# A change to a kernel

A Trainium2 kernel in raw Bass. Each change is traced through the code before it is run; then its result is given, and at the end why.

## The inputs

From the reference program:

~~~python
kernel_name = 'mk_adaln_ffn_d1_seqx_r4_10e621'
~~~

The reference program's inputs, by name, type and shape:

~~~text
x: float32 [8, 256, 1024]
itok_B_1_14: int32 [8]
L0_cond_weight: float32 [16, 1024, 1024]
L0_ffn_gamma: float32 [1024]
L0_ffn_beta: float32 [1024]
L0_ffn_w1: float32 [1024, 1024]
L0_ffn_b1: float32 [1024]
L0_ffn_w3: float32 [1024, 1024]
L0_ffn_b3: float32 [1024]
~~~

## The kernel

This version passes the check below. Parts that the changes do not touch are left out, as marked.

~~~python
from contextlib import ExitStack
import concourse.bass as bass
from concourse import mybir
F32 = mybir.dt.float32
F32R = mybir.dt.float32r
BF16 = mybir.dt.bfloat16
I16 = mybir.dt.int16
I32 = mybir.dt.int32
ALU = mybir.AluOpType
ACT = mybir.ActivationFunctionType
AX_X = mybir.AxisListType.X
P = 128
BLK = 32
BANK = 512
# ... lines 15 to 18 left out
def adaln_ffn_kernel(nc, x, ids, weight, gamma, beta, w1, b1, w3, b3, out):
    B, S, D = x.shape
    N_ADAPTERS = weight.shape[0]
    TT = S // P
    KH = D // BANK
    CH = 2
# ... lines 25 to 31 left out
    JX = D // NQ
    JQ = JX // CH
    KB = BANK // BLK
    SB = S // BLK
# ... lines 36 to 42 stand in the diff
    LAST = B - 1
    assert (TT, KH, UNITS, CP) == (2, 2, 4, 2) and CB * S == CU * BANK and B == 8
    with ExitStack() as ctx:
        def sb(name, shape, dtype):
            return ctx.enter_context(nc.sbuf_tensor(name, shape, dtype))
# ... lines 48 to 57 left out
        x_lo = sb("x_lo", [P, CB, S], F32R)
        x_res = sb("x_res", [P, TT, D], F32)
        y = sb("y", [P, TT, D], F32)
        h_r = sb("h_r", [P, TT, D], F32)
        a = sb("a", [P, TT, D], F32)
        o = sb("o", [P, TT, D], F32)
        q_t = sb("q_t", [P, TT, CB, P], BF16)
# ... lines 65 to 71 stand in the diff
        magic = sb("magic", [P, 1], F32)
        minus_half = sb("minus_half", [P, TT], F32)
        minus_one = sb("minus_one", [P, TT], F32)
        eps = sb("eps", [P, TT], F32)
        act_warm = sb("act_warm", [P, 1], F32)
        ids_sb = sb("ids_sb", [1, B], I32)
        stats = sb("stats", [P, TT, KH, 6], F32)
# ... lines 79 to 81 left out
        rstd = sb("rstd", [P, TT], F32)
        shift = sb("shift", [P, TT], F32)
        h_max, h_scale, h_inv = (sb(n, [P, 2 * TT], F32) for n in ("h_max", "h_scale", "h_inv"))
        g_max, g_scale, g_inv = (sb(n, [P, 2 * TT], F32) for n in ("g_max", "g_scale", "g_inv"))
        g_half_max = sb("g_half_max", [P, KH], F32)
        wq_max, wq_scale, wq_inv = (sb(n, [P, PREP], F32) for n in ("wq_max", "wq_scale", "wq_inv"))
        x_first = o
# ... lines 89 to 96 stand in the diff
        q_last = w_nat[:, 1].rearrange("p k j -> p (k j)").bitcast(BF16).rearrange(
            "p (n t c k) -> p n t c k", n=2, t=TT, k=P)
        x_last = x_nat[:].rearrange("p sb j -> p (sb j)").rearrange("p (t d) -> p t d", d=D)
        o_last = x_t_rows
        a_ps = psum("a_ps", [P, TT, BANK])
        f_ps = psum("f_ps", [P, KH, BANK])
        t_ps = psum("t_ps", [P, NK, CP, BANK])
# ... lines 104 to 110 left out
        first_loaded = [sem(f"first_loaded{j}") for j in range(len(FIRST))]
        w_loaded = [sem(f"w_loaded{s}") for s in range(2)]
        prep_loaded = [sem(f"prep_loaded{i}") for i in range(PREP)]
# ... lines 114 to 118 left out
        rows_ready = sem("rows_ready")
        first_transposed = sem("first_transposed")
# ... lines 121 to 130 left out
        y_copied = sem("y_copied")
        y_stats = sem("y_stats")
# ... lines 133 to 138 left out
        gamma_done = sem("gamma_done")
        h_ready = sem("h_ready")
# ... lines 141 to 143 left out
        h_rounded = sem("h_rounded")
# ... lines 145 to 147 left out
        ffn1_scaled = sem("ffn1_scaled")
# ... lines 149 to 157 left out
        ffn2_scaled = sem("ffn2_scaled")
# ... lines 159 to 162 left out
        wq_scale_ready = sem("wq_scale_ready")
        wq_inv_ready = sem("wq_inv_ready")
        wq_rounded = sem("wq_rounded")
        wq_transposed = sem("wq_transposed")
        wq_ready = sem("wq_ready")
        scale_row_done = sem("scale_row_done")
        scale_row_ready = sem("scale_row_ready")
# ... lines 170 to 174 left out
        last_half_gelu = sem("last_half_gelu")
        g_half_max_ready = sem("g_half_max_ready")
# ... lines 177 to 182 stand in the diff
            if u % CH == CH - 1 and k == NK - 1:
                eng.wait_ge(y_done, UNITS * b + TT * (u // CH) + TT)
            else:
                eng.wait_ge(w_used, (PIECES - KH) * b + (CH * NK - 1) * (u // CH) + NK * (u % CH) + k + 1)
        def blocks_of(k):
            return slice(CP * k, CP * (k + 1))
        def half_of(half):
            return slice(half * BANK, (half + 1) * BANK)
        def first_step(j):
            item, k = FIRST[j]
            banks = (t_ps[:, 0], t_ps[:, 1], f_ps[:])[FIRST_BUF[j]]
# ... lines 194 to 198 left out
        def first_piece(item, k):
            return FIRST.index((item, k))
        block = ctx.enter_context(nc.Block())
        @block.sync
        def _(sp):
            def load_unit(b, u):
                adapter = sp.value_load(ids_sb[0:1, bass.ds(b, 1)], min_val=0, max_val=N_ADAPTERS - 1)
                if isinstance(b, int) and b == 1 and u < 2:
                    sp.wait_ge(first_transposed, first_piece(1 + u, NK - 1) + 1)
                else:
                    sp.wait_ge(w_transposed, piece_no(b, u - 2, NK - 1) + 1)
                kh, ch = divmod(u, CH)
# ... lines 211 to 216 left out
            def load_x(b):
                if not (isinstance(b, int) and b == 1):
                    sp.wait_ge(x_transposed, b - 1)
                for q in range(NQ):
                    src = x[bass.ds(b, 1), :, q * JX:(q + 1) * JX]
                    sp.dma_start(x_nat[BLK * q:BLK * (q + 1)], src.rearrange("o (sb s) j -> s (o sb) j", s=BLK)
# ... lines 223 to 229 stand in the diff
                sp.dma_start(x_res[:], src).then_inc(x_res_loaded, 16)
            def load_first_x():
                for half in range(CH):
                    cols = half_of(half)
                    sp.dma_start(x_first[:, :, cols], x[0, :, cols].rearrange("(t p) j -> p t j", p=P)
                                 ).then_inc(first_loaded[first_piece(0, half)], 16)
            def load_first_unit(u):
                adapter = sp.value_load(ids_sb[0:1, 0:1], min_val=0, max_val=N_ADAPTERS - 1)
                kh, ch = divmod(u, CH)
                for k in range(NK):
                    width = BANK // NK
                    j0 = ch * BANK + k * width
                    src = weight[bass.ds(adapter, 1), kh * BANK:(kh + 1) * BANK, j0:j0 + width]
                    sp.dma_start(w_first[u][:, :, k * width:(k + 1) * width],
                                 src.rearrange("o (rb p) j -> p (o rb) j", p=P)
# ... lines 245 to 258 stand in the diff
                sp.wait_ge(out_ready, TT * b + t + 1)
                dst = out[bass.ds(b, 1), t * P:(t + 1) * P, :].rearrange("o p d -> (o p) d")
                sp.dma_start(dst, o[:, t, :]).then_inc(stored[t], 16)
# ... lines 262 to 271 left out
            sp.dma_start(ids_sb[:], ids.rearrange("(o n) -> o n", o=1)).then_inc(ids_loaded, 16)
            load_first_x()
            sp.wait_ge(ids_loaded, 16)
            load_first_unit(0)
            load_first_unit(1)
            for k, src in enumerate((gamma, beta, b1, b3)):
                sp.dma_start(rows_1[k], src.rearrange("(o n) -> o n", o=1)).then_inc(rows_loaded, 16)
            load_first_unit(2)
            load_first_unit(3)
            load_prep(range(0, 4))
            load_x(1)
# ... lines 283 to 299 stand in the diff
            load_unit(3, 1)
            store(0, 1)
            load_residual(1)
            load_unit(3, 2)
            load_x(4)
            load_unit(3, 3)
            with sp.Fori(3, LAST - 1) as p:
                period(p)
            period(LAST - 1)
            sp.wait_ge(x_transposed, LAST)
            sp.dma_start(x_last, x[LAST].rearrange("(t p) d -> p t d", p=P)).then_inc(x_last_loaded, 16)
# ... lines 311 to 315 left out
            for t in range(TT):
                for half in range(KH):
                    sp.wait_ge(last_out_ready, KH * t + half + 1)
                    sp.dma_start(out[LAST, t * P:(t + 1) * P, half_of(half)], o_last[:, t, half_of(half)]
                                 ).then_inc(last_stored, 16)
            for t in range(TT):
                sp.wait_ge(stored[t], 16 * LAST)
            sp.wait_ge(last_stored, 16 * TT * KH)
        @block.gpsimd
        def _(pool):
            def normalisers(n, tiles):
                mean, variance = (mean_var[:, tiles, k:k + 1].rearrange("p t o -> p (t o)") for k in (0, 1))
                pool.tensor_tensor(var_eps[:, tiles], variance, eps[:, tiles], ALU.add).then_inc(var_eps_ready, 1)
                pool.tensor_tensor(minus_mean[:, tiles], mean, minus_one[:, tiles], ALU.mult).then_inc(minus_mean_ready, 1)
                pool.wait_ge(var_eps_ready, n + 1)
                pool.tensor_tensor(rstd[:, tiles], var_eps[:, tiles], minus_half[:, tiles], ALU.pow).then_inc(rstd_ready, 1)
                pool.wait_ge(minus_mean_ready, n + 1)
                pool.wait_ge(rstd_ready, n + 1)
                pool.tensor_tensor(shift[:, tiles], minus_mean[:, tiles], rstd[:, tiles], ALU.mult).then_inc(shift_ready, 1)
            def normalisers_of(b):
                pool.wait_ge(mean_var_ready, TT * (b + 1))
                wait_past(pool, normed, TT * b)
                normalisers(b, slice(0, TT))
# ... lines 339 to 347 stand in the diff
                pool.wait_ge(scale_row_ready, 2)
                pool.tensor_tensor(o[:, t, :], o[:, t, :], w_scale_row[:, 1, :], ALU.mult).then_inc(out_scaled, 1)
                pool.wait_ge(out_scaled, n)
                pool.wait_ge(x_b3_ready, n)
                pool.tensor_tensor(o[:, t, :], o[:, t, :], x_res[:, t, :], ALU.add).then_inc(out_ready, 1)
            def residual(f):
                pool.wait_ge(x_res_loaded, 16 * (f + 1))
                for t in range(TT):
                    pool.tensor_tensor(x_res[:, t, :], x_res[:, t, :], b3_row, ALU.add).then_inc(x_b3_ready, 1)
            def add_b1(f, t):
                pool.wait_ge(ffn1_scaled, KH * (TT * f + t + 1))
                pool.tensor_tensor(a[:, t, :], a[:, t, :], b1_row, ALU.add).then_inc(ffn1_biased, 1)
            def low_x(b, ch):
                half = slice(CU * ch, CU * (ch + 1))
# ... lines 362 to 370 stand in the diff
                add_b1(p - 2, 1)
                for t in range(TT):
                    scale_and_shift(p - 1, t)
                for t in range(TT):
                    finish(p - 2, t)
                low_x(p + 1, 0)
# ... lines 377 to 382 left out
            pool.memset(magic[:], MAGIC).then_inc(consts_ready, 1)
# ... lines 384 to 390 left out
                                   pattern=[[-1, P]], channel_multiplier=1).then_inc(consts_ready, 1)
            pool.wait_ge(consts_ready, CONSTS)
# ... lines 393 to 419 stand in the diff
            low_x(3, 1)
            with pool.Fori(3, LAST) as p:
# ... lines 422 to 424 left out
            for t in range(TT):
                scale_and_shift(f, t)
# ... lines 427 to 436 left out
            pool.wait_ge(ffn1_scaled, KH * (TT * LAST + 1))
            pool.tensor_tensor(a_last[:, 0], a_last[:, 0], b1_row, ALU.add).then_inc(ffn1_biased, 1)
            pool.wait_ge(x_last_loaded, 16)
            for t in range(TT):
                pool.tensor_tensor(x_last[:, t], x_last[:, t], b3_row, ALU.add).then_inc(x_b3_ready, 1)
            for t in range(TT):
                n = TT * f + t + 1
                pool.wait_ge(ffn2_scaled, n)
                pool.tensor_tensor(o[:, t, :], o[:, t, :], w_scale_row[:, 1, :], ALU.mult).then_inc(out_scaled, 1)
                pool.wait_ge(out_scaled, n)
                pool.tensor_tensor(o[:, t, :], o[:, t, :], x_res[:, t, :], ALU.add).then_inc(out_ready, 1)
        @block.scalar
        def _(act):
            def split_first(j):
                banks, hi, _ = first_step(j)
                act.wait_ge(first_transposed, j + 1)
                act.activation(hi, banks, ACT.Copy).then_inc(first_hi_ready, 1)
            def split_w(b, u, k):
                act.wait_ge(w_transposed, piece_no(b, u, k) + 1)
                wait_piece_used(act, b - 1, u, k)
                act.activation(w_hi[:, u, blocks_of(k)], t_ps[:, k], ACT.Copy).then_inc(w_hi_ready, 1)
            def split_x(b, ch):
                half = slice(CU * ch, CU * (ch + 1))
                act.wait_ge(x_transposed, b)
                wait_piece_used(act, b - 1, CH + ch, NK - 1)
                act.activation(x_hi[:, half], x_t[:, half], ACT.Copy).then_inc(x_hi_ready, 1)
# ... lines 463 to 478 stand in the diff
                act.activation(q_t[:, t], transposed(f_ps[:, 0], I16), ACT.Copy).then_inc(h_t_ready, 1)
            def gelu(f, t):
                act.wait_ge(ffn1_biased, TT * f + t + 1)
                act.activation(a[:, t, :], a[:, t, :], ACT.Gelu).then_inc(g_ready, 1)
            def round_g(f, t):
                act.wait_ge(g_inv_ready, TT * f + t + 1)
                act.activation(a[:, t, :], a[:, t, :], ACT.Identity, scale=g_inv[:, t:t + 1], bias=magic[:]
                               ).then_inc(g_rounded, 1)
# ... lines 487 to 496 stand in the diff
                    act.wait_ge(wq_transposed, i + 1)
                    rows_of_tile = slice((i % RT) * P, (i % RT + 1) * P)
                    act.activation(w_q[i // RT][:, :, rows_of_tile], transposed(f_ps[:, i % 2], I16), ACT.Copy
                                   ).then_inc(wq_ready, 1)
            def take_scale_row(n):
                act.wait_ge(scale_row_done, n + 1)
                act.activation(w_scale_row[:, n, :].rearrange("p (h k) -> p h k", k=BANK), f_ps[:], ACT.Copy
                               ).then_inc(scale_row_ready, 1)
            def period(p, units):
# ... lines 506 to 508 left out
                split_w(*u0, 0)
                take_g(p - 2, 0)
# ... lines 511 to 524 stand in the diff
                split_x(p + 1, 0)
                split_w(*u3, 0)
                split_w(*u3, 1)
                take_h(p - 1, 1)
                gelu(p - 1, 0)
                copy_y(p, 1)
                round_g(p - 1, 0)
                split_x(p + 1, 1)
            def both(b, u):
                for k in range(NK):
                    split_w(b, u, k)
            def last_period():
                f = LAST - 1
                def copy_last(t, kh):
                    banks = (a_ps[:, kh], t_ps[:, 1, kh])[t]
                    act.wait_ge(y_done, UNITS * LAST + KH * t + kh + 1)
                    act.wait_ge(h_rounded, TT * f + t + 1)
                    act.activation(y[:, t, half_of(kh)], banks, ACT.Copy).then_inc(y_copied, 1)
                normalise(f, 0)
                normalise(f, 1)
                split_w(LAST, 3, 0)
                take_g(f - 1, 0)
# ... lines 547 to 559 stand in the diff
                act.wait_ge(h_transposed, TT * f + 2)
                act.activation(q_t[:, 1], transposed(a_ps[:, 0], I16), ACT.Copy).then_inc(h_t_ready, 1)
                act.wait_ge(h_transposed, TT * LAST + 1)
                act.activation(q_last[:, 0, 0], transposed(t_ps[:, 0, 0], I16), ACT.Copy).then_inc(h_t_ready, 1)
                gelu(f, 0)
                round_g(f, 0)
                gelu(f, 1)
                act.wait_ge(h_transposed, TT * LAST + 2)
                act.activation(q_last[:, 0, 1], transposed(t_ps[:, 1, 0], I16), ACT.Copy).then_inc(h_t_ready, 1)
# ... lines 569 to 573 left out
                act.activation(q_t[:, 1], transposed(a_ps[:, 0], I16), ACT.Copy).then_inc(g_t_ready, 1)
                act.wait_ge(g_inv_ready, TT * LAST + 1)
                act.activation(a_last[:, 0], a_last[:, 0], ACT.Identity, scale=g_inv[:, TT:TT + 1], bias=magic[:]
                               ).then_inc(g_rounded, 1)
                for half in range(KH):
# ... lines 579 to 649 stand in the diff
            with act.Fori(3, LAST) as p:
                period(p, ((p, 2), (p, 3), (p + 1, 0), (p + 1, 1)))
# ... lines 652 to 654 left out
        def _(dve):
            def low_first(j):
                banks, hi, lo = first_step(j)
                dve.wait_ge(first_hi_ready, j + 1)
                dve.tensor_tensor(lo, banks, hi.bitcast(F32), ALU.subtract).then_inc(first_lo_ready, 1)
            def transpose_w(b, u, k):
                n = piece_no(b, u, k)
                dve.wait_ge(w_loaded[u % 2], 16 * NQ * (2 * (b - 1) + u // 2 + 1))
                if isinstance(b, int) and n < NK:
                    dve.wait_ge(first_lo_ready, len(FIRST))
# ... lines 665 to 669 left out
            def low_w(b, u, k):
                dve.wait_ge(w_hi_ready, piece_no(b, u, k) + 1)
                dve.tensor_tensor(w_lo[:, u, blocks_of(k)], t_ps[:, k], w_hi[:, u, blocks_of(k)].bitcast(F32),
                                  ALU.subtract).then_inc(w_lo_ready, 1)
            def transpose_x(b):
                dve.wait_ge(x_loaded, 16 * NQ * b)
                if isinstance(b, int) and b == 1:
                    dve.wait_ge(rows_ready, 4)
                else:
                    dve.wait_ge(x_lo_ready, CH * (b - 1))
                dve.transpose(x_t[:].rearrange("p c (sb s) -> p sb c s", s=BLK),
                              x_nat[:].rearrange("p sb (c r) -> p sb c r", r=BLK)).then_inc(x_transposed, 1)
            def statistics(b, kh):
                for t in range(TT):
# ... lines 684 to 690 stand in the diff
                wait_past(dve, shift_ready, b)
                for t in range(TT):
                    dve.bn_aggr(mean_var[:, t, :], stats[:, t].rearrange("p h s -> p (h s)")
                                ).then_inc(mean_var_ready, 1)
            def scales(maximum, scale, inverse, n, max_n, max_ready, scale_ready, inv_ready):
                dve.wait_ge(max_ready, max_n)
                dve.tensor_scalar(scale, maximum, 1.0 / QMAX, SMIN, ALU.mult, ALU.max).then_inc(scale_ready, 1)
                dve.wait_ge(scale_ready, n)
# ... lines 699 to 705 stand in the diff
                       h_max_ready, h_scale_ready, h_inv_ready)
            def scales_g(f, t, src, col):
                dve.wait_ge(g_ready, TT * f + t + 1)
                dve.tensor_reduce(g_max[:, col:col + 1], src, AX_X, ALU.max, apply_absolute_value=True
                                  ).then_inc(g_max_ready, 1)
                n = TT * f + t + 1
                scales(g_max[:, col:col + 1], g_scale[:, col:col + 1], g_inv[:, col:col + 1], n, n,
                       g_max_ready, g_scale_ready, g_inv_ready)
            def max_prep(tiles):
                for i in tiles:
                    dve.wait_ge(prep_loaded[i], 16)
                    dve.tensor_reduce(wq_max[:, i:i + 1], prep_slot[i], AX_X, ALU.max, apply_absolute_value=True
                                      ).then_inc(wq_max_ready, 1)
            def scales_prep(part):
                tiles = PARTS[part]
                columns = slice(tiles[0], tiles[-1] + 1)
                scales(wq_max[:, columns], wq_scale[:, columns], wq_inv[:, columns], part + 1, tiles[-1] + 1,
                       wq_max_ready, wq_scale_ready, wq_inv_ready)
            def rescale1(f, t, ps=f_ps, dst=a, col=None):
                if isinstance(f, int) and f == 0:
                    dve.wait_ge(scale_row_ready, 1)
                col = t if col is None else col
                for half in range(KH):
                    dve.wait_ge(ffn1_done, KH * (TT * f + t) + half + 1)
                    dve.scalar_tensor_tensor(dst[:, t, half_of(half)], ps[:, half, :], h_scale[:, col:col + 1],
                                             w_scale_row[:, 0, half_of(half)], ALU.mult, ALU.mult
                                             ).then_inc(ffn1_scaled, 1)
            def both(step, b, u):
                for k in range(NK):
                    step(b, u, k)
# ... lines 736 to 756 left out
            def last_period():
# ... lines 758 to 765 left out
                def last_h(t):
# ... lines 767 to 777 left out
                    dve.tensor_scalar(h_r[:, t, :], y[:, t, :], h_inv[:, TT + t:TT + t + 1], magic[:], ALU.mult, ALU.add
                                      ).then_inc(h_rounded, 1)
# ... lines 780 to 795 left out
                for half in range(KH):
                    part = a_last[:, 1, half_of(half)]
                    dve.wait_ge(ffn1_done, KH * (TT * LAST + 1) + half + 1)
# ... lines 799 to 802 left out
                    dve.tensor_tensor(part, part, b1_row[:, half_of(half)], ALU.add).then_inc(last_half_biased, 1)
                for half in range(KH):
                    dve.wait_ge(last_half_gelu, half + 1)
                    dve.tensor_reduce(g_half_max[:, half:half + 1], a_last[:, 1, half_of(half)], AX_X, ALU.max,
                                      apply_absolute_value=True).then_inc(g_half_max_ready, 1)
                dve.wait_ge(g_half_max_ready, KH)
# ... lines 809 to 816 left out
                for t in range(TT):
                    dve.wait_ge(x_b3_ready, TT * LAST + t + 1)
                    for half in range(KH):
                        part = o_last[:, t, half_of(half)]
                        dve.wait_ge(ffn2_done, KH * (TT * LAST + t) + half + 1)
# ... lines 822 to 824 left out
                        dve.wait_ge(last_scaled, KH * t + half + 1)
# ... lines 826 to 829 left out
            max_prep((0, 1))
            low_first(6)
            low_first(7)
            max_prep((2, 3))
# ... lines 834 to 890 stand in the diff
                period(p, ((p, 2), (p, 3), (p + 1, 0), (p + 1, 1)))
            both(transpose_w, LAST, 2)
            both(low_w, LAST, 2)
            last_period()
        @block.tensor
        def _(pe):
            def products(u, t, k, ps):
                kh, ch = divmod(u, CH)
# ... lines 899 to 906 left out
            def piece(b, u, k):
                if isinstance(b, int) and b == 0:
                    pe.wait_ge(first_lo_ready, first_piece(1 + u, k) + 1)
                else:
                    pe.wait_ge(w_lo_ready, piece_no(b, u, k) + 1)
                    if u < CH and k == 0:
                        pe.wait_ge(x_lo_ready, CH * (b - 1) + u + 1)
                if u % CH == 0 and k == 0:
                    wait_past(pe, y_copied, UNITS * b + TT * (u // CH))
                for t in range(TT):
                    last = products(u, t, k, a_ps[:, t, :])
                    if u % CH == CH - 1 and k == NK - 1:
                        last.then_inc(y_done, 1)
                    elif t == TT - 1:
                        last.then_inc(w_used, 1)
            def transpose_tile(src, bank, done):
                halves = src.bitcast(BF16).rearrange("p (k two) -> p k two", two=2)[:, :, 0]
                blocks = transposed(bank, BF16)
                for c in range(CB):
                    last = pe.transpose(blocks[:, c, :], halves[:, c * P:(c + 1) * P], ident_16[:])
# ... lines 927 to 936 stand in the diff
                if t == 0:
                    pe.wait_ge(ffn1_scaled, KH * (TT * f + TT))
                else:
                    pe.wait_ge(ffn2_scaled, TT * f + 1)
                transpose_tile(a[:, t, :], f_ps[:, 0], g_transposed)
            def product(q, w, ps, done):
# ... lines 943 to 946 left out
            def ffn1(f, t):
                pe.wait_ge(h_t_ready, TT * f + t + 1)
                if isinstance(f, int) and f == 0 and t == 0:
                    pe.wait_ge(wq_ready, RT)
                product(q_t[:, t], w_q[0], f_ps, ffn1_done)
            def ffn2(f, t):
                pe.wait_ge(g_t_ready, TT * f + t + 1)
                if isinstance(f, int) and f == 0 and t == 0:
                    pe.wait_ge(wq_ready, PREP)
                product(q_t[:, t], w_q[1], f_ps, ffn2_done)
            def transpose_first(j):
                item, k = FIRST[j]
                pe.wait_ge(first_loaded[j], 16)
                banks = first_step(j)[0]
                before = [i for i in range(j) if FIRST_BUF[i] == FIRST_BUF[j]]
                if before:
                    pe.wait_ge(first_lo_ready, before[-1] + 1)
                for n in range(CP):
                    c = CP * k + n
                    for r in range(RB):
                        if item == 0:
                            t = r % TT
                            dst = banks[:, 2 * n + r // TT, t * P:(t + 1) * P]
                            src = x_first[:, t, (2 * c + r // TT) * P:(2 * c + r // TT + 1) * P]
                        else:
                            dst = banks[:, n, r * P:(r + 1) * P]
                            src = w_first[item - 1][:, r, c * P:(c + 1) * P]
                        last = pe.transpose(dst, src, ident[:])
                last.then_inc(first_transposed, 1)
            def prepare(tiles):
                for i in tiles:
# ... lines 978 to 992 stand in the diff
                    dst = f_ps[:, i // RB, (i % RB) * P:(i % RB + 1) * P]
                    last = pe.transpose(dst, column, ident[:])
                last.then_inc(scale_row_done, 1)
            def period(p):
                piece(p, 0, 0)
                transpose_g(p - 2, 0)
                piece(p, 0, 1)
# ... lines 1000 to 1012 left out
            def last_period():
                f = LAST - 1
                def unit(u, t):
# ... lines 1016 to 1018 left out
                    kh, ch = divmod(u, CH)
                    if t == 0 and u == 0:
                        pe.wait_ge(y_copied, UNITS * LAST)
                    ps = (a_ps[:, kh], t_ps[:, 1, kh])[t]
# ... lines 1023 to 1039 left out
                pe.wait_ge(h_rounded, TT * f + 2)
                pe.wait_ge(y_copied, UNITS * LAST + 2)
                transpose_tile(h_r[:, 1, :], a_ps[:, 0], h_transposed)
                pe.wait_ge(h_rounded, TT * LAST + 1)
# ... lines 1044 to 1048 left out
                pe.wait_ge(h_rounded, TT * LAST + 2)
                pe.wait_ge(y_copied, UNITS * LAST + 4)
                transpose_tile(h_r[:, 1, :], t_ps[:, 1, 0], h_transposed)
                pe.wait_ge(g_rounded, TT * f + 1)
                pe.wait_ge(ffn1_scaled, KH * (TT * f + 1))
# ... lines 1054 to 1058 left out
                pe.wait_ge(ffn1_scaled, KH * (TT * f + 2))
                transpose_tile(a[:, 1, :], a_ps[:, 0], g_transposed)
                pe.wait_ge(g_rounded, TT * LAST + 1)
                pe.wait_ge(ffn1_scaled, KH * (TT * LAST + 1))
# ... lines 1063 to 1066 left out
                pe.wait_ge(last_half_scaled, KH)
# ... lines 1068 to 1078 left out
            piece(0, 0, 1)
            transpose_first(5)
            transpose_first(6)
            piece(0, 1, 0)
            transpose_first(7)
# ... lines 1084 to 1124 stand in the diff
            piece(2, 3, 0)
            transpose_h(1, 0)
            piece(2, 3, 1)
            ffn1(1, 0)
            transpose_h(1, 1)
            ffn1(1, 1)
# ... lines 1131 to 1149 left out
~~~

## The check

Each version is built for the chip and then run in the instruction-level simulator with its race detector on. The run must end, and the outputs must be finite and agree with the reference within bounds. A version can fail by a data race, a semaphore race, a deadlock, NaN or inf, wrong values, a read of memory that it has not written, or a refusal by the build. The simulator fills memory that was never written with NaN and refuses most reads of bytes that still belong to an earlier tile.

## Change 1, to the kernel above

~~~diff
--- before.py
+++ after.py
@@ -36,7 +36,7 @@
     RB = BANK // P
     RT = D // P
     PREP = 2 * RT
-    PARTS = (range(0, 4), range(4, 8), range(8, 12), range(12, 14), range(14, 16))
+    PARTS = (range(0, 4), range(4, 8), range(8, 12), range(12, 16))
     FIRST = ((0, 0), (1, 0), (1, 1), (0, 1), (2, 0), (2, 1), (3, 0), (3, 1), (4, 0), (4, 1))
     FIRST_BUF = (0, 1, 2, 0, 1, 2, 0, 1, 0, 1)
     CONSTS = 7
@@ -65,7 +65,7 @@
         w_q = [sb(f"w{n}_q", [P, CB, D], BF16) for n in (1, 3)]
         w_scale_row = sb("w_scale_row", [P, 2, D], F32)
         rows = sb("rows", [P, 4, D], F32)
-        prep_x = sb("prep_x", [P, 2, D], F32)
+        y_first = sb("y_first", [P, TT, D], F32)
         gamma_row, beta_row, b1_row, b3_row = (rows[:, k] for k in range(4))
         ident = sb("ident", [P, P], F32)
         ident_16 = sb("ident_16", [P, P], BF16)
@@ -89,8 +89,8 @@
         w_first = [buf.rearrange("p k j -> p (k j)").rearrange("p (rb j) -> p rb j", j=BANK)
                    for buf in (w_nat[:, 0], w_nat[:, 1], a[:], h_r[:])]
         w3_slots = w_q[1][:].rearrange("p c n -> p (c n)").bitcast(F32).rearrange("p (k n) -> p k n", n=D)
-        prep_slot = ([w3_slots[:, k] for k in range(4)] + [x_res[:, 0], x_res[:, 1], w_scale_row[:, 0], w_scale_row[:, 1]]
-                     + [a[:, 0], a[:, 1], prep_x[:, 0], prep_x[:, 1], x_res[:, 0], o[:, 0], o[:, 1], w_scale_row[:, 1]])
+        prep_slot = ([w3_slots[:, k] for k in range(4)] + [y[:, 0], y[:, 1], w_scale_row[:, 0], w_scale_row[:, 1]]
+                     + [a[:, 0], a[:, 1], x_res[:, 0], x_res[:, 1], o[:, 0], o[:, 1], w_scale_row[:, 1], y_first[:, 0]])
         x_t_rows = x_t[:].rearrange("p c s -> p (c s)").rearrange("p (t d) -> p t d", d=D)
         rows_1 = [y[0:1, 0], y[0:1, 1], x_t_rows[0:1, 0], x_t_rows[0:1, 1]]
         a_last = w_nat[:, 0].rearrange("p k j -> p (k j)").rearrange("p (t d) -> p t d", d=D)
@@ -177,6 +177,8 @@
         def wait_past(eng, semaphore, count):
             if not (isinstance(count, int) and count <= 0):
                 eng.wait_ge(semaphore, count)
+        def rows_of(b):
+            return y_first if isinstance(b, int) and b == 0 else y
         def piece_no(b, u, k):
             return PIECES * (b - 1) + NK * u + k
         def wait_piece_used(eng, b, u, k):
@@ -223,7 +225,7 @@
                                  ).then_inc(x_loaded, 16)
             def load_residual(b):
                 if isinstance(b, int) and b == 0:
-                    sp.wait_ge(wq_transposed, 13)
+                    sp.wait_ge(wq_transposed, 12)
                 else:
                     sp.wait_ge(out_ready, TT * b)
                 src = x[bass.ds(b, 1)].rearrange("o (t p) d -> p (o t) d", p=P)
@@ -245,14 +247,16 @@
                                  ).then_inc(first_loaded[first_piece(1 + u, k)], 16)
             def load_prep(tiles):
                 for i in tiles:
-                    if i == 8:
+                    if i == 4:
+                        sp.wait_ge(rows_ready, 2)
+                    elif i == 8:
                         sp.wait_ge(first_transposed, first_piece(3, 1) + 1)
                     elif i == 12:
-                        sp.wait_ge(wq_transposed, 5)
-                    elif i == 13:
                         sp.wait_ge(first_transposed, first_piece(0, 1) + 1)
+                    elif i == 14:
+                        sp.wait_ge(wq_transposed, RT)
                     elif i == 15:
-                        sp.wait_ge(wq_transposed, RT)
+                        sp.wait_ge(h_rounded, 1)
                     src = (w1, w3)[i // RT][(i % RT) * P:(i % RT + 1) * P, :]
                     sp.dma_start(prep_slot[i], src).then_inc(prep_loaded[i], 16)
             def store(b, t):
@@ -283,17 +287,18 @@
             load_unit(1, 0)
             load_prep(range(4, 8))
             load_unit(1, 1)
-            load_prep(range(8, 12))
+            load_prep(range(8, 10))
             load_unit(1, 2)
+            load_x(2)
+            load_prep(range(10, 14))
             load_unit(1, 3)
-            load_prep(range(12, 15))
-            load_x(2)
-            load_prep(range(15, 16))
+            load_prep(range(14, 15))
             load_unit(2, 0)
             load_unit(2, 1)
+            load_prep(range(15, 16))
+            load_x(3)
             load_residual(0)
             load_unit(2, 2)
-            load_x(3)
             load_unit(2, 3)
             load_unit(3, 0)
             store(0, 0)
@@ -339,9 +344,10 @@
             def scale_and_shift(f, t):
                 n = TT * f + t + 1
                 pool.wait_ge(normed, n)
-                pool.tensor_tensor(y[:, t, :], y[:, t, :], gamma_row, ALU.mult).then_inc(gamma_done, 1)
+                row = rows_of(f)[:, t, :]
+                pool.tensor_tensor(row, row, gamma_row, ALU.mult).then_inc(gamma_done, 1)
                 pool.wait_ge(gamma_done, n)
-                pool.tensor_tensor(y[:, t, :], y[:, t, :], beta_row, ALU.add).then_inc(h_ready, 1)
+                pool.tensor_tensor(row, row, beta_row, ALU.add).then_inc(h_ready, 1)
             def finish(f, t):
                 n = TT * f + t + 1
                 pool.wait_ge(ffn2_scaled, n)
@@ -362,9 +368,9 @@
                 pool.wait_ge(x_hi_ready, CH * (b - 1) + ch + 1)
                 pool.tensor_tensor(x_lo[:, half], x_t[:, half], x_hi[:, half].bitcast(F32), ALU.subtract
                                    ).then_inc(x_lo_ready, 1)
-            def round_prep(part):
+            def round_prep(part, tiles):
                 pool.wait_ge(wq_inv_ready, part + 1)
-                for i in PARTS[part]:
+                for i in tiles:
                     pool.tensor_scalar(prep_slot[i], prep_slot[i], wq_inv[:, i:i + 1], magic[:],
                                        ALU.mult, ALU.add).then_inc(wq_rounded, 1)
             def period(p):
@@ -393,27 +399,26 @@
             pool.wait_ge(rows_loaded, 64)
             for k in range(4):
                 pool.partition_broadcast(rows[:, k], rows_1[k]).then_inc(rows_ready, 1)
-            round_prep(0)
+            round_prep(0, range(0, 4))
             low_x(1, 0)
-            round_prep(1)
+            round_prep(1, range(4, 8))
             low_x(1, 1)
             normalisers_of(0)
             for t in range(TT):
                 scale_and_shift(0, t)
-            round_prep(2)
             low_x(2, 0)
+            low_x(2, 1)
+            round_prep(2, range(8, 12))
+            normalisers_of(1)
             add_b1(0, 0)
-            round_prep(3)
-            normalisers_of(1)
-            low_x(2, 1)
+            scale_and_shift(1, 0)
             add_b1(0, 1)
-            round_prep(4)
-            for t in range(TT):
-                scale_and_shift(1, t)
+            scale_and_shift(1, 1)
+            round_prep(3, range(12, 16))
             residual(0)
+            low_x(3, 0)
             for t in range(TT):
                 finish(0, t)
-            low_x(3, 0)
             add_b1(1, 0)
             residual(1)
             normalisers_of(2)
@@ -463,16 +468,19 @@
             def copy_y(b, kh):
                 for t in range(TT):
                     act.wait_ge(y_done, UNITS * b + TT * kh + t + 1)
-                    wait_past(act, h_rounded, TT * (b - 1) + t + 1)
-                    act.activation(y[:, t, half_of(kh)], a_ps[:, t, :], ACT.Copy).then_inc(y_copied, 1)
+                    if isinstance(b, int) and b == 1:
+                        act.wait_ge(wq_transposed, 6)
+                    else:
+                        wait_past(act, h_rounded, TT * (b - 1) + t + 1)
+                    act.activation(rows_of(b)[:, t, half_of(kh)], a_ps[:, t, :], ACT.Copy).then_inc(y_copied, 1)
             def normalise(b, t):
                 act.wait_ge(shift_ready, b + 1)
-                act.activation(y[:, t, :], y[:, t, :], ACT.Identity, scale=rstd[:, t:t + 1],
+                act.activation(rows_of(b)[:, t, :], rows_of(b)[:, t, :], ACT.Identity, scale=rstd[:, t:t + 1],
                                bias=shift[:, t:t + 1]).then_inc(normed, 1)
             def round_h(f, t):
                 act.wait_ge(h_inv_ready, TT * f + t + 1)
                 wait_past(act, h_transposed, TT * (f - 1) + t + 1)
-                act.activation(h_r[:, t, :], y[:, t, :], ACT.Identity, scale=h_inv[:, t:t + 1], bias=magic[:]
+                act.activation(h_r[:, t, :], rows_of(f)[:, t, :], ACT.Identity, scale=h_inv[:, t:t + 1], bias=magic[:]
                                ).then_inc(h_rounded, 1)
             def take_h(f, t):
                 act.wait_ge(h_transposed, TT * f + t + 1)
@@ -487,10 +495,10 @@
             def take_g(f, t):
                 act.wait_ge(g_transposed, TT * f + t + 1)
                 act.activation(q_t[:, t], transposed(f_ps[:, 0], I16), ACT.Copy).then_inc(g_t_ready, 1)
-            def scale_ffn2(f, t, banks=f_ps):
+            def scale_ffn2(f, t, ps=f_ps):
                 act.wait_ge(ffn2_done, KH * (TT * f + t + 1))
                 wait_past(act, stored[t], 16 * f)
-                act.activation(o[:, t, :].rearrange("p (h k) -> p h k", k=BANK), banks, ACT.Identity,
+                act.activation(o[:, t, :].rearrange("p (h k) -> p h k", k=BANK), ps[:], ACT.Identity,
                                scale=g_scale[:, t:t + 1]).then_inc(ffn2_scaled, 1)
             def take_prep(tiles):
                 for i in tiles:
@@ -511,14 +519,14 @@
                 gelu(p - 2, 1)
                 split_w(*u0, 1)
                 round_g(p - 2, 1)
-                scale_ffn2(p - 2, 0, f_ps[:])
+                scale_ffn2(p - 2, 0)
                 round_h(p - 1, 0)
                 split_w(*u1, 0)
                 take_g(p - 2, 1)
                 split_w(*u1, 1)
                 round_h(p - 1, 1)
                 copy_y(p, 0)
-                scale_ffn2(p - 2, 1, f_ps[:])
+                scale_ffn2(p - 2, 1)
                 split_w(*u2, 0)
                 split_w(*u2, 1)
                 take_h(p - 1, 0)
@@ -547,13 +555,13 @@
                 split_w(LAST, 3, 1)
                 gelu(f - 1, 1)
                 round_g(f - 1, 1)
-                scale_ffn2(f - 1, 0, f_ps[:])
+                scale_ffn2(f - 1, 0)
                 round_h(f, 0)
                 copy_last(0, 0)
                 take_g(f - 1, 1)
                 copy_last(0, 1)
                 round_h(f, 1)
-                scale_ffn2(f - 1, 1, f_ps[:])
+                scale_ffn2(f - 1, 1)
                 copy_last(1, 0)
                 take_h(f, 0)
                 copy_last(1, 1)
@@ -579,71 +587,67 @@
                     part = a_last[:, 1, half_of(half)]
                     act.wait_ge(last_half_biased, half + 1)
                     act.activation(part, part, ACT.Gelu).then_inc(last_half_gelu, 1)
-                scale_ffn2(f, 0, f_ps[:])
+                scale_ffn2(f, 0)
                 act.wait_ge(g_transposed, TT * LAST + 1)
                 act.activation(q_last[:, 1, 0], transposed(t_ps[:, 0, 0], I16), ACT.Copy).then_inc(g_t_ready, 1)
                 act.wait_ge(g_transposed, TT * LAST + 2)
                 act.activation(q_last[:, 1, 1], transposed(t_ps[:, 1, 0], I16), ACT.Copy).then_inc(g_t_ready, 1)
-                scale_ffn2(f, 1, a_ps[:])
+                scale_ffn2(f, 1, a_ps)
             act.wait_ge(consts_ready, CONSTS)
             act.activation(act_warm[:], magic[:], ACT.Gelu).then_inc(act_warmed, 1)
-            for j in range(8):
+            for j in range(len(FIRST)):
                 split_first(j)
-            act.wait_ge(rows_ready, 2)
             copy_y(0, 0)
-            split_first(8)
+            both(1, 0)
             take_prep((0, 1))
-            split_first(9)
+            split_x(1, 0)
             take_prep((2, 3))
-            both(1, 0)
-            split_x(1, 0)
-            take_prep((4, 5))
             copy_y(0, 1)
             split_x(1, 1)
-            take_prep((6, 7))
-            take_scale_row(0)
             both(1, 1)
+            take_prep((4, 5))
             normalise(0, 0)
             normalise(0, 1)
+            take_prep((6, 7))
             both(1, 2)
+            take_scale_row(0)
+            copy_y(1, 0)
+            both(1, 3)
+            split_x(2, 0)
             round_h(0, 0)
-            take_prep((8, 9))
+            take_h(0, 0)
             round_h(0, 1)
-            copy_y(1, 0)
-            take_prep((10, 11))
-            both(1, 3)
-            take_h(0, 0)
-            split_x(2, 0)
             both(2, 0)
+            split_x(2, 1)
             take_h(0, 1)
+            copy_y(1, 1)
             gelu(0, 0)
-            copy_y(1, 1)
-            round_g(0, 0)
-            split_x(2, 1)
+            both(2, 1)
             normalise(1, 0)
             normalise(1, 1)
-            both(2, 1)
+            round_g(0, 0)
+            take_prep((8, 9))
+            gelu(0, 1)
+            take_prep((10, 11))
+            both(2, 2)
+            round_h(1, 0)
             take_prep((12, 13))
-            gelu(0, 1)
+            round_h(1, 1)
+            round_g(0, 1)
+            copy_y(2, 0)
             take_prep((14, 15))
             take_scale_row(1)
             take_g(0, 0)
-            round_g(0, 1)
-            split_w(2, 2, 0)
-            round_h(1, 0)
-            round_h(1, 1)
-            copy_y(2, 0)
-            scale_ffn2(0, 0, f_ps[:])
+            both(2, 3)
+            scale_ffn2(0, 0)
             take_g(0, 1)
-            split_w(2, 2, 1)
-            scale_ffn2(0, 1, f_ps[:])
-            both(2, 3)
+            split_x(3, 0)
+            scale_ffn2(0, 1)
             take_h(1, 0)
-            split_x(3, 0)
             both(3, 0)
-            take_h(1, 1)
             gelu(1, 0)
             copy_y(2, 1)
+            take_h(1, 1)
             round_g(1, 0)
             split_x(3, 1)
             both(3, 1)
@@ -684,7 +688,7 @@
                     dve.wait_ge(y_copied, UNITS * b + TT * kh + t + 1)
                     if kh == 0:
                         wait_past(dve, mean_var_ready, TT * (b - 1) + t + 1)
-                    dve.bn_stats(stats[:, t, kh, :], y[:, t, half_of(kh)]).then_inc(y_stats, 1)
+                    dve.bn_stats(stats[:, t, kh, :], rows_of(b)[:, t, half_of(kh)]).then_inc(y_stats, 1)
             def mean_and_variance(b):
                 dve.wait_ge(consts_ready, CONSTS)
                 dve.wait_ge(y_stats, UNITS * b + UNITS)
@@ -699,7 +703,7 @@
                 dve.reciprocal(inverse, scale).then_inc(inv_ready, 1)
             def scales_h(f, t, col):
                 dve.wait_ge(h_ready, TT * f + t + 1)
-                dve.tensor_reduce(h_max[:, col:col + 1], y[:, t, :], AX_X, ALU.max, apply_absolute_value=True
+                dve.tensor_reduce(h_max[:, col:col + 1], rows_of(f)[:, t, :], AX_X, ALU.max, apply_absolute_value=True
                                   ).then_inc(h_max_ready, 1)
                 n = TT * f + t + 1
                 scales(h_max[:, col:col + 1], h_scale[:, col:col + 1], h_inv[:, col:col + 1], n, n,
@@ -834,57 +838,53 @@
             scales_prep(0)
             low_first(8)
             low_first(9)
-            statistics(0, 0)
             transpose_x(1)
             both(transpose_w, 1, 0)
-            max_prep((4, 5))
+            statistics(0, 0)
             both(low_w, 1, 0)
-            max_prep((6, 7))
+            max_prep(range(4, 8))
             scales_prep(1)
             both(transpose_w, 1, 1)
             statistics(0, 1)
             mean_and_variance(0)
             both(low_w, 1, 1)
             both(transpose_w, 1, 2)
+            both(low_w, 1, 2)
+            transpose_x(2)
+            both(transpose_w, 1, 3)
+            scales_h(0, 0, 0)
+            both(low_w, 1, 3)
+            scales_h(0, 1, 1)
+            statistics(1, 0)
+            both(transpose_w, 2, 0)
             max_prep((8, 9))
-            both(low_w, 1, 2)
-            scales_h(0, 0, 0)
+            both(low_w, 2, 0)
+            rescale1(0, 0)
             max_prep((10, 11))
             scales_prep(2)
-            scales_h(0, 1, 1)
-            both(transpose_w, 1, 3)
-            statistics(1, 0)
-            both(low_w, 1, 3)
-            rescale1(0, 0)
-            transpose_x(2)
-            both(transpose_w, 2, 0)
-            max_prep((12, 13))
-            scales_prep(3)
-            both(low_w, 2, 0)
-            scales_g(0, 0, a[:, 0, :], 0)
-            max_prep((14, 15))
-            scales_prep(4)
+            rescale1(0, 1)
             statistics(1, 1)
             mean_and_variance(1)
-            rescale1(0, 1)
             both(transpose_w, 2, 1)
             both(low_w, 2, 1)
+            scales_g(0, 0, a[:, 0, :], 0)
+            max_prep(range(12, 16))
+            scales_prep(3)
             both(transpose_w, 2, 2)
+            scales_h(1, 0, 0)
+            both(low_w, 2, 2)
             scales_g(0, 1, a[:, 1, :], 1)
-            low_w(2, 2, 0)
-            scales_h(1, 0, 0)
             scales_h(1, 1, 1)
-            low_w(2, 2, 1)
             statistics(2, 0)
             both(transpose_w, 2, 3)
             both(low_w, 2, 3)
             transpose_x(3)
             both(transpose_w, 3, 0)
+            both(low_w, 3, 0)
             rescale1(1, 0)
-            both(low_w, 3, 0)
-            scales_g(1, 0, a[:, 0, :], 0)
             statistics(2, 1)
             mean_and_variance(2)
+            scales_g(1, 0, a[:, 0, :], 0)
             both(transpose_w, 3, 1)
             both(low_w, 3, 1)
             with dve.Fori(3, LAST) as p:
@@ -927,10 +927,12 @@
                 last.then_inc(done, 1)
             def transpose_h(f, t):
                 pe.wait_ge(h_rounded, TT * f + t + 1)
-                if t == 0:
-                    wait_past(pe, ffn2_scaled, TT * f)
+                if t == 1:
+                    pe.wait_ge(ffn1_scaled, KH * (TT * f + 1))
+                elif isinstance(f, int) and f == 0:
+                    pe.wait_ge(scale_row_ready, 1)
                 else:
-                    pe.wait_ge(ffn1_scaled, KH * (TT * f + 1))
+                    pe.wait_ge(ffn2_scaled, TT * f)
                 transpose_tile(h_r[:, t, :], f_ps[:, 0], h_transposed)
             def transpose_g(f, t):
                 pe.wait_ge(g_rounded, TT * f + t + 1)
@@ -978,15 +980,13 @@
                     pe.wait_ge(wq_rounded, i + 1)
                     if i < 2:
                         pe.wait_ge(first_lo_ready, 6)
-                    elif i == RT:
-                        pe.wait_ge(scale_row_ready, 1)
-                    elif i != RT + 1:
+                    elif RT <= i < RT + 2:
+                        pe.wait_ge(ffn1_scaled, KH * TT)
+                    else:
                         pe.wait_ge(wq_ready, i - 1)
-                    if i == 12:
-                        pe.wait_ge(ffn1_scaled, KH * TT)
                     transpose_tile(prep_slot[i], f_ps[:, i % 2], wq_transposed)
             def scale_row(n):
-                pe.wait_ge(wq_scale_ready, (2, len(PARTS))[n])
+                pe.wait_ge(wq_scale_ready, len(PARTS) // 2 * (n + 1))
                 pe.wait_ge(wq_ready, RT * (n + 1))
                 for i in range(RT):
                     column = wq_scale[:, RT * n + i:RT * n + i + 1].broadcast_to([P, P])
@@ -1084,41 +1084,40 @@
             piece(0, 1, 1)
             transpose_first(8)
             piece(0, 2, 0)
-            prepare((0, 1))
             transpose_first(9)
             piece(0, 2, 1)
+            prepare((0, 1))
+            piece(0, 3, 0)
             prepare((2, 3))
-            piece(0, 3, 0)
             piece(0, 3, 1)
+            piece(1, 0, 0)
+            piece(1, 0, 1)
             prepare((4, 5))
-            piece(1, 0, 0)
+            piece(1, 1, 0)
             prepare((6, 7))
-            piece(1, 0, 1)
+            piece(1, 1, 1)
             scale_row(0)
-            piece(1, 1, 0)
-            piece(1, 1, 1)
-            prepare((8, 9))
             piece(1, 2, 0)
-            prepare((10, 11))
             piece(1, 2, 1)
-            pe.wait_ge(wq_ready, 12)
             transpose_h(0, 0)
             piece(1, 3, 0)
             ffn1(0, 0)
             piece(1, 3, 1)
             transpose_h(0, 1)
+            ffn1(0, 1)
             piece(2, 0, 0)
-            ffn1(0, 1)
+            prepare((8, 9))
             piece(2, 0, 1)
+            prepare((10, 11))
+            piece(2, 1, 0)
             prepare((12, 13))
-            piece(2, 1, 0)
+            piece(2, 1, 1)
             prepare((14, 15))
             scale_row(1)
             pe.wait_ge(scale_row_ready, 2)
             transpose_g(0, 0)
-            piece(2, 1, 1)
+            piece(2, 2, 0)
             ffn2(0, 0)
-            piece(2, 2, 0)
             transpose_g(0, 1)
             piece(2, 2, 1)
             ffn2(0, 1)
~~~

### Trace

1. Hunks in order.
- PARTS goes from five parts to four, the last being 12..15.
- `prep_x` [P,2,D] becomes `y_first` [P,TT,D].
- `prep_slot`: 4,5 to `y`; 8,9 stay in `a`; 10,11 to `x_res`; 12,13 to `o`; 14 to `w_scale_row[:, 1]`; 15 to `y_first[:, 0]`.
- `rows_of(b)` is new: `y_first` for b=0, else `y`.
- `load_residual(0)` waits wq_transposed 12. `load_prep` has new waits at 4, 12, 14, 15. The SP order changes.
- Pool: `scale_and_shift` uses rows_of; `round_prep` takes tiles; the prologue is reordered.
- Act: `copy_y(1, .)` waits wq_transposed 6; normalise and round_h use rows_of; `scale_ffn2` takes `ps`; the prologue is reordered.
- DVE: statistics and scales_h use rows_of; the prologue is reordered.
- PE: new waits in `transpose_h`, `prepare` and `scale_row`; `pe.wait_ge(wq_ready, 12)` is gone; the order changes.

2. Space and shapes. TT=2, so `y_first` is as large as `prep_x`. `ps[:]` on `a_ps` or `f_ps` gives [P,2,BANK], as the old callers passed. Both close.

3. Does tile 4 overwrite the gamma row in `y`? rows_1[0] and rows_1[1] sit in `y[0:1, 0]` and `y[0:1, 1]`. SP waits `rows_ready, 2`, raised by the first two broadcasts on Pool. Both of those source rows have been read. `copy_y(0, .)` now writes `y_first`, so its removed rows_ready wait is not needed. Closed.

4. `copy_y(1, .)` overwrites slots 4 and 5. Tile 5 is the sixth `wq_transposed`, and PE matmuls complete in program order by the Trainium skill's TensorE page. `act.wait_ge(wq_transposed, 6)` closes it. For b=2 the wait is h_rounded 3 and 4, the readers of `y` for f=1. Closed.

5. Other slot reuse. Slot 14 reuses slot 7's memory, and `wq_transposed, RT` = 8 covers tile 7. Slots 12 and 13 lie in `x_first`; first_piece(0,1)+1 = 4 covers both x pieces. Slot 15 waits h_rounded 1, which comes after round_h(0,0) has read `y_first[:, 0]`. Residual 0 waits 12, after tiles 10 and 11 in `x_res`. Slots 8 and 9 wait first_transposed 8, covering w_first[2] in `a`. The loads close.

6. Who else writes `a` while tiles 8 and 9 are in it? `rescale1(0, t)` has `dst=a` and writes `dst[:, t, half_of(half)]`. Before the change, PE had `pe.wait_ge(wq_ready, 12)` ahead of transpose_h(0,0), so ffn1(0,0), and rescale1 behind it, came only after tiles 8..11 had been transposed and taken. Now PE runs transpose_h(0,0), piece(1,3,0), ffn1(0,0), piece(1,3,1), transpose_h(0,1), ffn1(0,1), piece(2,0,0), and only then `prepare((8, 9))`.

7. The DVE order is now max_prep((8,9)), low_w(2,0), rescale1(0,0), max_prep((10,11)), scales_prep(2), rescale1(0,1). `rescale1(0, 0)` waits scale_row_ready 1 and ffn1_done 1 and 2, then writes `a[:, 0]`. Part 2's inverses come later on DVE, so `round_prep(2, range(8, 12))`, which waits `wq_inv_ready, 3`, cannot have touched slot 8. Tile 8 of w3 is therefore replaced by FFN1 output before it is rounded.

8. Can the machine get that far, or does it stall first?
- Act reaches take_h(0,0) after both(1,3), split_x(2,0) and round_h(0,0). PE's transpose_h(0,0) waits scale_row_ready 1, raised earlier by take_scale_row(0).
- scale_row(0) needs wq_scale_ready 4//2*1 = 2 and wq_ready 8, both available from parts 0 and 1 and take_prep up to 7.
- split_x(2,0) needs piece(1,2,1), which stands before transpose_h(0,0) on PE.
- DVE reaches rescale1(0,0) after low_w(2,0), which needs Act's both(2,0). Act places that before take_h(0,1), so there is no cycle. Units (2,0) and (2,1) are loaded once wq_transposed is 8 and units (1,2) and (1,3) are transposed.
- transpose_h(0,1) waits ffn1_scaled 2, which rescale1(0,0) gives; take_h(0,1) and ffn1(0,1) follow.
- Pool passes low_x(2,0) and low_x(2,1). The latter needs split_x(2,1), hence piece(1,3,1), which follows ffn1(0,0). Pool then reaches round_prep(2).
No deadlock stands before the overlap.

9. Is slot 9 ordered against `rescale1(0, 1)`? DVE's rescale1(0,1) waits `ffn1_done` 3 and 4, then writes `a[:, 1]`. Those increments come from PE's ffn1(0,1), which waits h_t_ready 2 and depends on no rounding or transpose of a tile of part 2. Pool's round_prep(2) reads and writes `a[:, 1]` for i=9 after only `wq_inv_ready, 3`, raised by scales_prep(2) before rescale1(0,1). Neither waits for the other. Could PE close it? `RT <= i < RT + 2` waits ffn1_scaled KH*TT = 4, but that holds back only PE's transpose, and PE's wq_rounded wait does not hold back DVE. The Pool and DVE accesses of `a[:, 1]` are unordered, and both write.

10. A second pair: after round_prep(2), Pool runs `add_b1(0, 0)`, waiting ffn1_scaled 2, which is already met. It writes `a[:, 0]` while PE's transpose of tile 8 reads the same bytes. Pool waits for no wq_transposed there, so this pair is unordered too.

11. Remaining places. `f_ps`: tiles 8 and 9 wait ffn1_scaled 4, so both ffn1 results have left the banks; tiles 10 to 15 alternate under `wq_ready, i - 1`. transpose_h(1,0) waits ffn2_scaled 2. scale_row(1) waits wq_scale_ready 4, matching four parts. take_scale_row(1) overwrites slot 14 after wq_ready 16. These close.

12. Ranking. The lost tile 8 would give finite wrong values at the end of a run, but the detector is on. The unordered pair on `a[:, 1]` (Pool rounding tile 9 against DVE rescale1(0,1)) and the pair on `a[:, 0]` exist by the absence of any semaphore path, and are met in the prologue. The forecast is a data race on `a`, from dropping the wq_ready 12 wait while slots 8 and 9 stay there.

Verdict before the run: it fails with a data race (chance of passing: 3 in 100).

### Result

The version deadlocked.

~~~text
DeadlockException: Deadlock detected!
simulate(): machine quiescent with 42 timeline(s) still parked — deadlock:
  core 0 I-1204: parked on SemWait { wait: SyncWait { sync_type: semaphore, id: 140, ant_name: Some("first_transposed"), wait_mode: sem_ge_imm, wait_value: Some(10), wait_reg: None }, receive_overhead_ns: 8 }
  core 0 I-1673: parked on SemWait { wait: SyncWait { sync_type: semaphore, id: 141, ant_name: Some("first_hi_ready"), wait_mode: sem_ge_imm, wait_value: Some(10), wait_reg: None }, receive_overhead_ns: 7 }
  core 0 I-2384: parked on SemWait { wait: SyncWait { sync_type: semaphore, id: 151, ant_name: Some("y_copied"), wait_mode: sem_ge_imm, wait_value: Some(2), wait_reg: None }, receive_overhead_ns: 29 }
[cut]
~~~

## Trying a fix

Two of the parked waits form one cycle. PE is in piece(0, 2, 0): `u % CH == 0 and k == 0` gives y_copied TT*1 = 2. Those counts come from Act's copy_y(0, 0), which the change put behind split_first(9). That split waits first_transposed 10, from PE's transpose_first(9), which follows piece(0, 2, 0). DVE's first_hi_ready 10 is low_first(9), behind the same split. The rest of the message is cut. Act must copy before its tenth split; this leaves PE's order alone. Behind it stands the overlap of steps 6, 7, 9 and 10: slots 8 and 9 lie in `a` while FFN1 uses it. They move to `o`; tiles 12 and 13 reuse it after wq_transposed 10, so their loads move behind load_unit(2, 1).

~~~diff
--- before.py
+++ after.py
@@ -91,5 +91,5 @@
         w3_slots = w_q[1][:].rearrange("p c n -> p (c n)").bitcast(F32).rearrange("p (k n) -> p k n", n=D)
         prep_slot = ([w3_slots[:, k] for k in range(4)] + [y[:, 0], y[:, 1], w_scale_row[:, 0], w_scale_row[:, 1]]
-                     + [a[:, 0], a[:, 1], x_res[:, 0], x_res[:, 1], o[:, 0], o[:, 1], w_scale_row[:, 1], y_first[:, 0]])
+                     + [o[:, 0], o[:, 1], x_res[:, 0], x_res[:, 1], o[:, 0], o[:, 1], w_scale_row[:, 1], y_first[:, 0]])
         x_t_rows = x_t[:].rearrange("p c s -> p (c s)").rearrange("p (t d) -> p t d", d=D)
         rows_1 = [y[0:1, 0], y[0:1, 1], x_t_rows[0:1, 0], x_t_rows[0:1, 1]]
@@ -253,5 +253,5 @@
                         sp.wait_ge(first_transposed, first_piece(3, 1) + 1)
                     elif i == 12:
-                        sp.wait_ge(first_transposed, first_piece(0, 1) + 1)
+                        sp.wait_ge(wq_transposed, RT + 2)
                     elif i == 14:
                         sp.wait_ge(wq_transposed, RT)
@@ -291,9 +291,10 @@
             load_unit(1, 2)
             load_x(2)
-            load_prep(range(10, 14))
+            load_prep(range(10, 12))
             load_unit(1, 3)
             load_prep(range(14, 15))
             load_unit(2, 0)
             load_unit(2, 1)
+            load_prep(range(12, 14))
             load_prep(range(15, 16))
             load_x(3)
@@ -596,7 +597,8 @@
             act.wait_ge(consts_ready, CONSTS)
             act.activation(act_warm[:], magic[:], ACT.Gelu).then_inc(act_warmed, 1)
-            for j in range(len(FIRST)):
+            for j in range(len(FIRST) - 1):
                 split_first(j)
             copy_y(0, 0)
+            split_first(len(FIRST) - 1)
             both(1, 0)
             take_prep((0, 1))
~~~

copy_y(0, 0) needs y_done 2 from piece(0, 1, 1), which precedes transpose_first(8), so the cycle opens. The wait for first_transposed 8 covers x_first in `o`. Loads 12 and 13 need tiles 8 and 9, whose transposes need units (2, 0) at most, loaded before them; DVE asks for tile 12 only after scales_g(0, 0). No space is added. The remaining risk is another cycle or race in the long prologue, or in left-out lines. Chance of passing: 80 in 100.

The patched version passed the check.

The run confirms that the cycle is gone and that the new slot plan holds; the patched version was not run on a chip. No run tested the move of tiles 8 and 9 to `o` alone, and none reported a race on `a`. The patch cures the fault. It gives up the early loads of tiles 12 and 13. By the printed code, moving `transpose_first(9)` ahead of `piece(0, 2, 0)` on PE would also break this cycle.

## Why change 1 failed

The deciding rule is from the code: each engine's stream meets its waits in program order, so an increment that stands behind a wait cannot serve the work which that wait needs. A chip would hang too, since the Trainium skill's page "Debugging Trainium Hangs" names unsatisfiable semaphore waits as a cause of hangs; not run on a chip.

In the passing kernel Act ran only `range(8)`, then `copy_y(0, 0)`, and the last two splits after it, so PE's third unit could start first.

The trace in hindsight. Step 8 went wrong. It starts at `take_h(0,0)` and concludes "No deadlock stands before the overlap", assuming the streams get through the first items. No step visited Act's `for j in range(len(FIRST)):`, although the diff changes it from `range(8)`; step 3 looked at the `rows_ready` wait removed beside it and only asked about overwriting. Walking Act and PE from their first instruction shows the cycle.

The race on `a` in steps 6, 7 and 9 is supported by the printed code: PE reaches `ffn1(0, 1)` before tile 9's transpose, and nothing orders Pool against `rescale1(0, 1)`. It could only be met after the stall, so the failing version never reached it, and step 12's ranking was wrong. The pair of step 10 is unordered too: `normalisers_of(1)` stands between `round_prep(2, range(8, 12))` and `add_b1(0, 0)` on Pool, and its waits name no `wq_transposed`. The patched version takes slots 8 and 9 out of `a`, so its pass does not test that race.

To carry over. When a change puts a wait ahead of an increment on one engine, follow what feeds that wait back through the other engines' streams, and check that it does not stand behind a wait for that increment.
